# A change to a kernel

A Trainium2 kernel in Tile for eight cores. Each change is traced through the code before it is run; then its result is given, and at the end why.

## The inputs

From the reference program:

~~~python
kernel_name = 'mk_adj_preln_d2_adj_128_641b36'
def setup_float32(seed: int = 0):
    np.random.seed(seed)
    _w = jnp.asarray
    def _rec_inputs():
        import jax
        import jax.numpy as jnp
        _gk = jax.random.key(0)
        x = -0.003407 + 1.001 * jax.random.normal(jax.random.fold_in(_gk, 1), (3327, 128), jnp.float32)
        _a = jax.random.bernoulli(jax.random.fold_in(_gk, 2), 0.00961827, (3327, 3327))
        _a = jnp.logical_or(_a, jnp.swapaxes(_a, -1, -2))
        _a = jnp.logical_or(_a, jnp.eye(3327, dtype=bool))
        _af = _a.astype(jnp.float32)
        _af = _af * jax.random.uniform(jax.random.fold_in(_gk, 3), (3327, 3327), jnp.float32, 0.05, 1)
        adj = _af
        return x, adj
    x, adj = _rec_inputs()
    def _L0_gnn_setup():
        import jax, jax.numpy as jnp
        import numpy as np
        N = 1024
        IN_DIM = 128
        OUT_DIM = 128
        HEADS = 4
        def _gatv2_head(x, A_shape, w1, w2, a, Wlin):
            x1 = x @ w1
            x2 = x @ w2
            E = jax.nn.leaky_relu(x1[:, None, :] + x2[None, :, :], negative_slope=0.01)
            s = E @ a
            s = jnp.tanh(s / 8.0) * 8.0
            s = jnp.exp(s) * A_shape
            s = s / jnp.sum(s, axis=-1, keepdims=True)
            out = s @ x @ Wlin.T
            return jax.nn.leaky_relu(out, negative_slope=0.01)
        key = jax.random.key(0)
        ks = jax.random.split(key, 7)
        x = jax.random.normal(ks[0], (N, IN_DIM), dtype=jnp.float32)
        A_shape = jax.random.uniform(ks[1], (N, N), dtype=jnp.float32)
        w1 = jax.random.normal(ks[2], (HEADS, IN_DIM, OUT_DIM), dtype=jnp.float32)
        w2 = jax.random.normal(ks[3], (HEADS, IN_DIM, OUT_DIM), dtype=jnp.float32)
        a = jax.random.normal(ks[4], (HEADS, OUT_DIM), dtype=jnp.float32)
        Wlin = jax.random.normal(ks[5], (HEADS, OUT_DIM, IN_DIM), dtype=jnp.float32) * (1.0 / np.sqrt(IN_DIM))
        w = jax.random.normal(ks[6], (OUT_DIM * HEADS, OUT_DIM), dtype=jnp.float32)
        return {'x': x, 'A_shape': A_shape, 'w1': w1, 'w2': w2, 'a': a, 'Wlin': Wlin, 'w': w}
    _L0_gnn_all = _L0_gnn_setup()
    _L0_gnn_in = {k: v for k, v in _L0_gnn_all.items() if k in ('w1', 'w2', 'a', 'Wlin', 'w', )}
    del _L0_gnn_all
    def _L1_gnn_setup():
        import jax, jax.numpy as jnp
        import numpy as np
        N = 8192
        IN_DIM = 128
        OUT_DIM = 128
        EDGE_P = 0.002
        key = jax.random.key(0)
        k1, k2, k3, k4 = jax.random.split(key, 4)
        H = jax.random.normal(k1, (N, IN_DIM), dtype=jnp.float32)
        A = (jax.random.uniform(k2, (N, N)) < EDGE_P).astype(jnp.float32)
        limit = np.sqrt(6.0 / (IN_DIM + OUT_DIM)).astype(np.float32)
        W = jax.random.uniform(k3, (OUT_DIM, IN_DIM), minval=-limit, maxval=limit, dtype=jnp.float32)
        bound = 1.0 / np.sqrt(IN_DIM)
        b = jax.random.uniform(k4, (OUT_DIM,), minval=-bound, maxval=bound, dtype=jnp.float32)
        return {'H': H, 'A': A, 'W': W, 'b': b}
    _L1_gnn_all = _L1_gnn_setup()
    _L1_gnn_in = {k: v for k, v in _L1_gnn_all.items() if k in ('W', 'b', )}
    del _L1_gnn_all
    return {
        "x": x,
        "adj": adj,
        "L0_gnn_w1": _L0_gnn_in["w1"],
        "L0_gnn_w2": _L0_gnn_in["w2"],
        "L0_gnn_a": _L0_gnn_in["a"],
        "L0_gnn_Wlin": _L0_gnn_in["Wlin"],
        "L0_gnn_w": _L0_gnn_in["w"],
        "L1_gnn_W": _L1_gnn_in["W"],
        "L1_gnn_b": _L1_gnn_in["b"],
    }
def setup_inputs():
    return {k: jnp.asarray(v).astype(jnp.bfloat16) for k, v in setup_float32(0).items()}
~~~

## The kernel

This version passes the check below.

~~~python
import numpy as np
import ml_dtypes
import concourse.bass as bass
from concourse import mybir
dt = mybir.dt
OP = mybir.AluOpType
AF = mybir.ActivationFunctionType
BF = dt.bfloat16
F32 = dt.float32
PSUM = bass.MemoryType.PSUM
N = 3327
D = 128
H = 4
C = 104
NB = 32
R = 416
RT = 4
NP = 13
EPS = 1e-5
ALPHA = 0.01
def input_shard_spec():
    return {}
def bc(ap, axis, n):
    ap = ap.unsqueeze(axis)
    shape = list(ap.shape)
    shape[axis] = n
    return ap.broadcast_to(shape)
def kernel(tc, ins, outs):
    nc = tc.nc
    x, adj = ins["x"], ins["adj"]
    out = outs[0]
    pid = nc.partition_id()
    start = nc.snap(pid * R - ((pid + 7) // 8), min_val=0, max_val=N - R)
    ident_d = nc.inline_tensor(np.eye(128).astype(ml_dtypes.bfloat16), name="ident_c")
    with tc.tile_pool(name="keep", bufs=1) as K:
        ident = K.tile([128, 128], BF, name="ident")
        nc.sync.dma_start(out=ident[:], in_=ident_d[:, :])
        AT = K.tile([C, NB, R], BF, name="AT")
        h1 = K.tile([C, NB, D + 2], BF, name="h1")
        hT = K.tile([128, NB * C], BF, name="hT")
        hTo = K.tile([128, R], BF, name="hTo")
        xo = K.tile([C, RT, D], BF, name="xo")
        w1 = K.tile([128, H, D], BF, name="w1")
        w2 = K.tile([128, H, D], BF, name="w2")
        aT = K.tile([128, H], BF, name="aT")
        wlT = K.tile([128, H, D], BF, name="wlT")
        wo = K.tile([128, H, D], BF, name="wo")
        wgT = K.tile([128, D], BF, name="wgT")
        brow = K.tile([1, D], BF, name="brow")
        ones = K.tile([128, 128], BF, name="ones")
        dinv = K.tile([C, RT], F32, name="dinv")
        numN = K.tile([128, NP, D], BF, name="numN")
        nc.vector.memset(ones[:], 1.0)
        nc.vector.memset(h1[:, :, D:D + 2], 1.0)
        with tc.tile_pool(name="pro", bufs=1) as P, tc.tile_pool(name="prop", bufs=2, space=PSUM) as PP:
            xs = P.tile([C, NB + RT, D], BF, name="xs")
            nc.sync.dma_start(out=xs[:, 0:4, :], in_=x[0:R, :].rearrange("(b p) d -> p b d", p=C))
            nc.sync.dma_start(out=xs[:, 4:NB, :], in_=x[R - 1:N, :].rearrange("(b p) d -> p b d", p=C))
            nc.sync.dma_start(out=xs[:, NB:, :], in_=x[bass.ds(start, R), :].rearrange("(b p) d -> p b d", p=C))
            nc.scalar.dma_start(out=w2[:], in_=ins["L0_gnn_w2"][:, :, :].rearrange("h d f -> d h f"))
            nc.scalar.dma_start(out=w1[:], in_=ins["L0_gnn_w1"][:, :, :].rearrange("h d f -> d h f"))
            nc.scalar.dma_start(out=wo[:], in_=ins["L0_gnn_w"][:, :].rearrange("(h o) f -> o h f", o=D))
            nc.scalar.dma_start(out=brow[:], in_=ins["L1_gnn_b"][:].unsqueeze(0))
            wln = P.tile([128, H + 1, D], BF, name="wln")
            nc.scalar.dma_start(out=wln[:, 0:H, :], in_=ins["L0_gnn_Wlin"][:, :, :].rearrange("h o d -> o h d"))
            nc.scalar.dma_start(out=wln[:, H, :], in_=ins["L1_gnn_W"][:, :])
            an = P.tile([H, D], BF, name="an")
            nc.scalar.dma_start(out=an[:], in_=ins["L0_gnn_a"][:, :])
            An = P.tile([C, RT, NB * C], BF, name="An")
            nc.vector.memset(An[:, :, R:R + 1], 0.0)
            for t in range(RT):
                rows = adj[bass.ds(start + t * C, C), :]
                nc.sync.dma_start(out=An[:, t, 0:R], in_=rows[:, 0:R])
                nc.scalar.dma_start(out=An[:, t, R + 1:], in_=rows[:, R:N])
            nb = NB + RT
            st = P.tile([C, nb, 6], F32, name="st")
            mv = P.tile([C, nb, 2], F32, name="mv")
            rs = P.tile([C, nb], F32, name="rs")
            ve = P.tile([C, nb], F32, name="ve")
            nm = P.tile([C, nb], F32, name="nm")
            mh = P.tile([C, nb], F32, name="mh")
            nc.vector.memset(mh[:], -0.5)
            for b in range(nb):
                nc.vector.bn_stats(st[:, b, :], xs[:, b, :])
                nc.vector.bn_aggr(mv[:, b, :], st[:, b, :])
            nc.vector.tensor_scalar(ve[:], mv[:, :, 1], EPS, None, OP.add)
            nc.gpsimd.tensor_tensor(rs[:], ve[:], mh[:], OP.pow)
            nc.vector.scalar_tensor_tensor(nm[:], mv[:, :, 0], -1.0, rs[:], OP.mult, OP.mult)
            ho = P.tile([C, RT, D], BF, name="ho")
            for b in range(nb):
                dst = h1[:, b, 0:D] if b < NB else ho[:, b - NB, :]
                nc.vector.tensor_scalar(dst, xs[:, b, :], rs[:, b:b + 1], nm[:, b:b + 1], OP.mult, OP.add)
            nc.vector.tensor_scalar(h1[:, :, 0:D], h1[:, :, 0:D], 0.0, None, OP.max)
            nc.vector.tensor_scalar(ho[:], ho[:], 0.0, None, OP.max)
            nc.vector.tensor_copy(xo[:], xs[:, NB:, :])
            for q in range(4):
                ps = PP.tile([128, 8 * C], BF, name="ptr")
                for k in range(8):
                    nc.tensor.transpose(ps[:, k * C:(k + 1) * C], h1[:, 8 * q + k, 0:D], ident[0:C, 0:C])
                nc.scalar.copy(hT[:, 8 * q * C:8 * (q + 1) * C], ps[:])
            ps = PP.tile([128, 8 * C], BF, name="ptr")
            for k in range(RT):
                nc.tensor.transpose(ps[:, k * C:(k + 1) * C], ho[:, k, :], ident[0:C, 0:C])
            nc.scalar.copy(hTo[:], ps[:, 0:R])
            ps = PP.tile([128, (H + 1) * D], BF, name="ptr")
            for k in range(H + 1):
                nc.tensor.transpose(ps[:, k * D:(k + 1) * D], wln[:, k, :], ident[:])
            nc.scalar.copy(wlT[:], ps[:, 0:H * D])
            nc.scalar.copy(wgT[:], ps[:, H * D:])
            ps = PP.tile([128, H], BF, name="ptr")
            nc.tensor.transpose(ps[:], an[:], ident[0:H, 0:H])
            nc.scalar.copy(aT[:], ps[:])
            for q in range(NB // 2):
                ps = PP.tile([C, 2, R], BF, name="pat")
                for k in range(2):
                    for t in range(RT):
                        b = 2 * q + k
                        nc.tensor.transpose(ps[:, k, t * C:(t + 1) * C], An[:, t, b * C:(b + 1) * C], ident[0:C, 0:C])
                if q % 2:
                    nc.scalar.copy(AT[:, 2 * q:2 * q + 2, :], ps[:])
                else:
                    nc.vector.tensor_copy(AT[:, 2 * q:2 * q + 2, :], ps[:])
            pd = PP.tile([C, RT], F32, name="pd")
            for t in range(RT):
                for b in range(NB):
                    nc.tensor.matmul(pd[:, t:t + 1], AT[:, b, t * C:(t + 1) * C], ones[0:C, 0:1], start=(b == 0), stop=(b == NB - 1))
            dg = P.tile([C, RT], F32, name="dg")
            pos = P.tile([C, RT], F32, name="pos")
            dp = P.tile([C, RT], F32, name="dp")
            nc.vector.tensor_scalar(dg[:], pd[:], 1.0, None, OP.add)
            nc.vector.tensor_scalar(pos[:], dg[:], 0.0, None, OP.is_gt)
            nc.vector.tensor_tensor(dg[:], dg[:], pos[:], OP.mult)
            nc.vector.tensor_scalar(dp[:], pos[:], -1.0, 1.0, OP.mult, OP.add)
            nc.vector.tensor_tensor(dg[:], dg[:], dp[:], OP.add)
            nc.gpsimd.tensor_tensor(dp[:], dg[:], mh[:, 0:RT], OP.pow)
            nc.vector.tensor_tensor(dinv[:], dp[:], pos[:], OP.mult)
        dense_scores(tc, AT, h1, hT, hTo, w1, w2, aT, numN)
        layer_tail(tc, out, ident, AT, ones, xo, wlT, wo, wgT, brow, dinv, numN)
def dense_scores(tc, AT, h1, hT, hTo, w1, w2, aT, numN):
    nc = tc.nc
    with tc.tile_pool(name="fb", bufs=1) as P, tc.tile_pool(name="fbp", bufs=2, space=PSUM) as PP:
        x2T = P.tile([128, H, NB * C], BF, name="x2T")
        x1T = P.tile([128, H, R], F32, name="x1T")
        for h in range(H):
            ps = PP.tile([128, 512], F32, name="pfx")
            nc.tensor.matmul(ps[:, 0:R], w1[:, h, :], hTo[:], start=True, stop=True)
            nc.vector.tensor_copy(x1T[:, h, :], ps[:, 0:R])
            for q in range(8):
                ps = PP.tile([128, 512], F32, name="pfx")
                nc.tensor.matmul(ps[:, 0:R], w2[:, h, :], hT[:, q * R:(q + 1) * R], start=True, stop=True)
                nc.vector.tensor_copy(x2T[:, h, q * R:(q + 1) * R], ps[:, 0:R])
        with tc.For_i(0, NP, 1) as ip:
            ST = P.tile([C, NB, 128], BF, name="STf")
            with tc.For_i(0, 32, 1) as r:
                sc = PP.tile([C, H, NB], F32, name="pfs")
                th = P.tile([C, H, NB], F32, name="thf")
                for h in range(H):
                    b1 = P.tile([128, 1], F32, name="b1f")
                    nc.vector.tensor_copy(b1[:], x1T[:, h, bass.ds(ip * 32 + r, 1)])
                    z = P.tile([128, NB * C], BF, name="zf", bufs=2)
                    nc.scalar.activation(z[:], x2T[:, h, :], AF.Identity, bias=b1[:])
                    nc.vector.scalar_tensor_tensor(z[:], z[:], ALPHA, z[:], OP.mult, OP.max)
                    for b in range(NB):
                        nc.tensor.matmul(sc[:, h, b:b + 1], z[:, b * C:(b + 1) * C], aT[:, h:h + 1], start=True, stop=True)
                nc.scalar.activation(th[:], sc[:], AF.Tanh, scale=0.125)
                nc.scalar.activation(th[:], th[:], AF.Exp, scale=8.0)
                col = nc.snap((r // 16) * 64 + r % 16)
                for h in range(H):
                    nc.vector.tensor_tensor(ST[:, :, bass.ds(col + 16 * h, 1)],
                                            th[:, h, :].unsqueeze(2), AT[:, :, bass.ds(ip * 32 + r, 1)], OP.mult)
            pn = PP.tile([128, 512], F32, name="pfx")
            for b in range(NB):
                nc.tensor.matmul(pn[:, 0:D + 1], ST[:, b, :], h1[:, b, 0:D + 1], start=(b == 0), stop=(b == NB - 1))
            rc = P.tile([128, 1], F32, name="rcf")
            nc.vector.reciprocal(rc[:], pn[:, D:D + 1])
            nc.vector.tensor_scalar(numN[:, bass.ds(ip, 1), :].rearrange("p a d -> p (a d)"), pn[:, 0:D], rc[:], None, OP.mult)
def layer_tail(tc, out, ident, AT, ones, xo, wlT, wo, wgT, brow, dinv, numN):
    nc = tc.nc
    with tc.tile_pool(name="tail", bufs=1) as P, tc.tile_pool(name="tailp", bufs=2, space=PSUM) as PP:
        numT = P.tile([128, H, R], BF, name="numT")
        for q in range(2):
            n = 7 if q == 0 else 6
            ps = PP.tile([128, 7, 128], BF, name="pt")
            for k in range(n):
                nc.tensor.transpose(ps[:, k, :], numN[:, 7 * q + k, :], ident[:])
            dst = numT[:, :, q * 224:q * 224 + n * 32].rearrange("d h (k v i) -> d k v h i", v=2, i=16)
            src = ps[:, 0:n, :].rearrange("d k (v h i) -> d k v h i", v=2, h=H)
            for v in range(2):
                nc.vector.tensor_copy(dst[:, :, v], src[:, :, v])
        lh = P.tile([128, H, R], BF, name="lh")
        for h in range(H):
            ps = PP.tile([128, R], F32, name="po")
            nc.tensor.matmul(ps[:], wlT[:, h, :], numT[:, h, :], start=True, stop=True)
            zl = P.tile([128, R], F32, name="zl", bufs=2)
            nc.scalar.mul(zl[:], ps[:], ALPHA)
            nc.vector.tensor_tensor(lh[:, h, :], ps[:], zl[:], OP.max)
        px = PP.tile([C, RT, D], F32, name="px")
        for t in range(RT):
            for h in range(H):
                nc.tensor.matmul(px[:, t, :], lh[:, h, t * C:(t + 1) * C], wo[:, h, :], start=(h == 0), stop=(h == H - 1))
        xn = P.tile([C, RT, D], F32, name="xn")
        nc.vector.tensor_tensor(xn[:], px[:], xo[:], OP.add)
        st = P.tile([C, RT, 6], F32, name="st2")
        mv = P.tile([C, RT, 2], F32, name="mv2")
        ve = P.tile([C, RT], F32, name="ve2")
        rs = P.tile([C, RT], F32, name="rs2")
        nm = P.tile([C, RT], F32, name="nm2")
        mh = P.tile([C, RT], F32, name="mh2")
        nc.vector.memset(mh[:], -0.5)
        for t in range(RT):
            nc.vector.bn_stats(st[:, t, :], xn[:, t, :])
            nc.vector.bn_aggr(mv[:, t, :], st[:, t, :])
        nc.vector.tensor_scalar(ve[:], mv[:, :, 1], EPS, None, OP.add)
        nc.gpsimd.tensor_tensor(rs[:], ve[:], mh[:], OP.pow)
        nc.vector.scalar_tensor_tensor(nm[:], mv[:, :, 0], -1.0, rs[:], OP.mult, OP.mult)
        h2 = P.tile([C, RT, D], BF, name="h2")
        for t in range(RT):
            nc.scalar.activation(h2[:, t, :], xn[:, t, :], AF.Relu, bias=nm[:, t:t + 1], scale=rs[:, t:t + 1])
        ps = PP.tile([128, R], BF, name="pt")
        for t in range(RT):
            nc.tensor.transpose(ps[:, t * C:(t + 1) * C], h2[:, t, :], ident[0:C, 0:C])
        h2T = P.tile([128, R], BF, name="h2T")
        nc.vector.tensor_copy(h2T[:], ps[:])
        zs = P.tile([128, RT * D], BF, name="zs")
        nc.vector.memset(zs[:], 0.0)
        ph = PP.tile([C, RT, D], F32, name="px")
        for t in range(RT):
            nc.tensor.matmul(ph[:, t, :], h2T[:, t * C:(t + 1) * C], wgT[:], start=True, stop=False)
            nc.tensor.matmul(ph[:, t, :], ones[0:1, 0:C], brow[:], start=False, stop=True)
        for t in range(RT):
            nc.vector.tensor_scalar(zs[0:C, t * D:(t + 1) * D], ph[:, t, :], dinv[:, t:t + 1], None, OP.mult)
        za = P.tile([128, 8, RT * D], BF, name="za")
        with tc.collective(replica_groups=[list(range(8))], shared_outs=[za[:]], sems=1) as cc:
            (recv,) = cc.sems
            cc.remote_dma_broadcast_einops(za[:], zs[:], remote_sem=recv, repeat="R p f -> S p R f")
            cc.wait_inc(recv, 16, acquire=[za[:]])
        py = PP.tile([C, RT, D], F32, name="py")
        for t in range(RT):
            for b in range(NB):
                nc.tensor.matmul(py[:, t, :], AT[:, b, t * C:(t + 1) * C], za[0:C, b // 4, (b % 4) * D:(b % 4 + 1) * D],
                                 start=(b == 0), stop=(b == NB - 1))
        y = P.tile([C, RT, D], F32, name="y")
        yo = P.tile([128, RT * D], BF, name="yo")
        nc.vector.memset(yo[:], 0.0)
        nc.vector.tensor_tensor(y[:], py[:], zs[0:C, :].rearrange("p (t d) -> p t d", t=RT), OP.add)
        for t in range(RT):
            nc.scalar.activation(y[:, t, :], y[:, t, :], AF.Relu, scale=dinv[:, t:t + 1])
        nc.vector.tensor_tensor(yo[0:C, :].rearrange("p (t d) -> p t d", t=RT), y[:], xn[:], OP.add)
        ya = P.tile([128, 8, RT * D], BF, name="ya")
        with tc.collective(replica_groups=[list(range(8))], shared_outs=[ya[:]], sems=1) as cc:
            (recv,) = cc.sems
            cc.remote_dma_broadcast_einops(ya[:], yo[:], remote_sem=recv, repeat="R p f -> S p R f")
            cc.wait_inc(recv, 16, acquire=[ya[:]])
        yv = ya[0:C].rearrange("p r (t d) -> p (r t) d", d=D)
        nc.sync.dma_start(out=out[0:3 * C, :].rearrange("(b p) d -> p b d", p=C), in_=yv[:, 0:3, :])
        nc.scalar.dma_start(out=out[3 * C:R - 1, :], in_=yv[0:C - 1, 3, :])
        nc.sync.dma_start(out=out[R - 1:N, :].rearrange("(b p) d -> p b d", p=C), in_=yv[:, 4:NB, :])
~~~

## The check

Each version is built for the chip and then run in the instruction-level simulator with its race detector on. The run must end, and the outputs must be finite and agree with the reference within bounds. A version can fail by a data race, a semaphore race, a deadlock, NaN or inf, wrong values, a read of memory that it has not written, or a refusal by the build. The simulator fills memory that was never written with NaN and refuses most reads of bytes that still belong to an earlier tile. Tile gives a tile its slot at its first write; tiles of one tag take their slots in the order in which the code first writes them, while other ready work may be reordered; a deadlock over slots is found when the kernel is built. The race detector takes semaphore waits and drains, with what follows from them, as order. Queue order serves between TensorE's matmuls and transposes, except in the row-tile case below; on another engine it does not order a compute instruction's write after an earlier compute instruction's read, whatever the distance. It also counts as data races, when nothing orders them, two engines on one PSUM bank and 32-partition quadrant, reads included; two matmuls from different row tiles of one tiling mode into one bank and quadrant; and two Pool instructions in which different Q7 cores both read or both write the same 16 partitions, the cores being counted from each operand's start partition. A wait on an engine's compute instruction covers its earlier compute instructions. Most reads of SBUF or PSUM bytes last written under another tensor's name are refused, padding included.

## Change 1, to the kernel above

~~~diff
--- before.py
+++ after.py
@@ -18,6 +18,11 @@
 NP = 13
 EPS = 1e-5
 ALPHA = 0.01
+SEG = 13
+NSEG = 8
+CAP = 64
+NF = 56
+WX = H * D
 def input_shard_spec():
     return {}
 def bc(ap, axis, n):
@@ -32,115 +37,402 @@
     pid = nc.partition_id()
     start = nc.snap(pid * R - ((pid + 7) // 8), min_val=0, max_val=N - R)
     ident_d = nc.inline_tensor(np.eye(128).astype(ml_dtypes.bfloat16), name="ident_c")
+    wt = np.zeros((C, 248), np.float32)
+    for p in range(C):
+        wt[p, 120 + p // SEG] = 2.0 ** (p % SEG)
+    wt_d = nc.inline_tensor(wt.astype(ml_dtypes.bfloat16), name="wt_c")
+    mkd = nc.dram_tensor("mkd", [NB * NSEG, R], F32)
+    x1d = nc.dram_tensor("x1d", [R, WX], BF)
+    p1d = nc.dram_tensor("p1d", [R, NB * H], BF)
+    ljd = nc.dram_tensor("ljd", [NP, NB, 2, CAP], BF)
+    lid = nc.dram_tensor("lid", [NP, NB, 2, CAP], BF)
     with tc.tile_pool(name="keep", bufs=1) as K:
         ident = K.tile([128, 128], BF, name="ident")
-        nc.sync.dma_start(out=ident[:], in_=ident_d[:, :])
         AT = K.tile([C, NB, R], BF, name="AT")
         h1 = K.tile([C, NB, D + 2], BF, name="h1")
-        hT = K.tile([128, NB * C], BF, name="hT")
         hTo = K.tile([128, R], BF, name="hTo")
         xo = K.tile([C, RT, D], BF, name="xo")
         w1 = K.tile([128, H, D], BF, name="w1")
         w2 = K.tile([128, H, D], BF, name="w2")
         aT = K.tile([128, H], BF, name="aT")
+        a2 = K.tile([128, H, 2], BF, name="a2")
         wlT = K.tile([128, H, D], BF, name="wlT")
         wo = K.tile([128, H, D], BF, name="wo")
         wgT = K.tile([128, D], BF, name="wgT")
         brow = K.tile([1, D], BF, name="brow")
         ones = K.tile([128, 128], BF, name="ones")
+        onef = K.tile([128, 1], F32, name="onef")
         dinv = K.tile([C, RT], F32, name="dinv")
+        nnz = K.tile([1, 1], F32, name="nnz")
+        flag = K.tile([1, 1], dt.int32, name="flag")
+        cnt = K.tile([128, 2 * 4], F32, name="cnt")
+        prow = K.tile([128, 1], F32, name="prow")
+        idk = K.tile([128, 128], F32, name="idk")
         numN = K.tile([128, NP, D], BF, name="numN")
-        nc.vector.memset(ones[:], 1.0)
-        nc.vector.memset(h1[:, :, D:D + 2], 1.0)
-        with tc.tile_pool(name="pro", bufs=1) as P, tc.tile_pool(name="prop", bufs=2, space=PSUM) as PP:
-            xs = P.tile([C, NB + RT, D], BF, name="xs")
-            nc.sync.dma_start(out=xs[:, 0:4, :], in_=x[0:R, :].rearrange("(b p) d -> p b d", p=C))
-            nc.sync.dma_start(out=xs[:, 4:NB, :], in_=x[R - 1:N, :].rearrange("(b p) d -> p b d", p=C))
-            nc.sync.dma_start(out=xs[:, NB:, :], in_=x[bass.ds(start, R), :].rearrange("(b p) d -> p b d", p=C))
-            nc.scalar.dma_start(out=w2[:], in_=ins["L0_gnn_w2"][:, :, :].rearrange("h d f -> d h f"))
-            nc.scalar.dma_start(out=w1[:], in_=ins["L0_gnn_w1"][:, :, :].rearrange("h d f -> d h f"))
-            nc.scalar.dma_start(out=wo[:], in_=ins["L0_gnn_w"][:, :].rearrange("(h o) f -> o h f", o=D))
-            nc.scalar.dma_start(out=brow[:], in_=ins["L1_gnn_b"][:].unsqueeze(0))
-            wln = P.tile([128, H + 1, D], BF, name="wln")
-            nc.scalar.dma_start(out=wln[:, 0:H, :], in_=ins["L0_gnn_Wlin"][:, :, :].rearrange("h o d -> o h d"))
-            nc.scalar.dma_start(out=wln[:, H, :], in_=ins["L1_gnn_W"][:, :])
-            an = P.tile([H, D], BF, name="an")
-            nc.scalar.dma_start(out=an[:], in_=ins["L0_gnn_a"][:, :])
-            An = P.tile([C, RT, NB * C], BF, name="An")
-            nc.vector.memset(An[:, :, R:R + 1], 0.0)
-            for t in range(RT):
-                rows = adj[bass.ds(start + t * C, C), :]
-                nc.sync.dma_start(out=An[:, t, 0:R], in_=rows[:, 0:R])
-                nc.scalar.dma_start(out=An[:, t, R + 1:], in_=rows[:, R:N])
-            nb = NB + RT
-            st = P.tile([C, nb, 6], F32, name="st")
-            mv = P.tile([C, nb, 2], F32, name="mv")
-            rs = P.tile([C, nb], F32, name="rs")
-            ve = P.tile([C, nb], F32, name="ve")
-            nm = P.tile([C, nb], F32, name="nm")
-            mh = P.tile([C, nb], F32, name="mh")
-            nc.vector.memset(mh[:], -0.5)
-            for b in range(nb):
-                nc.vector.bn_stats(st[:, b, :], xs[:, b, :])
-                nc.vector.bn_aggr(mv[:, b, :], st[:, b, :])
-            nc.vector.tensor_scalar(ve[:], mv[:, :, 1], EPS, None, OP.add)
-            nc.gpsimd.tensor_tensor(rs[:], ve[:], mh[:], OP.pow)
-            nc.vector.scalar_tensor_tensor(nm[:], mv[:, :, 0], -1.0, rs[:], OP.mult, OP.mult)
-            ho = P.tile([C, RT, D], BF, name="ho")
-            for b in range(nb):
-                dst = h1[:, b, 0:D] if b < NB else ho[:, b - NB, :]
-                nc.vector.tensor_scalar(dst, xs[:, b, :], rs[:, b:b + 1], nm[:, b:b + 1], OP.mult, OP.add)
-            nc.vector.tensor_scalar(h1[:, :, 0:D], h1[:, :, 0:D], 0.0, None, OP.max)
-            nc.vector.tensor_scalar(ho[:], ho[:], 0.0, None, OP.max)
-            nc.vector.tensor_copy(xo[:], xs[:, NB:, :])
-            for q in range(4):
-                ps = PP.tile([128, 8 * C], BF, name="ptr")
+        with tc.tile_pool(name="xsp", bufs=1) as X:
+            XS = [[X.tile([128, 8, WX], BF, name=f"xs{v}{g}") for g in range(4)] for v in range(2)]
+            PL = [X.tile([128, 2, NB, H], BF, name=f"pl{v}") for v in range(2)]
+            with tc.tile_pool(name="pro", bufs=1) as P, tc.tile_pool(name="prop", bufs=2, space=PSUM) as PP:
+                prologue(tc, ins, start, P, PP, locals())
+            edge_scores(tc, AT, h1, a2, XS, PL, x1d, p1d, mkd, ljd, lid, ident, prow, idk, cnt, onef, nnz, flag, numN)
+        fl = nc.values_load(flag[0:1, 0:1], min_val=0, max_val=1)
+        with tc.If(fl != 0):
+            dense_scores(tc, ident, AT, h1, hTo, w1, w2, aT, numN)
+        layer_tail(tc, out, ident, AT, ones, xo, wlT, wo, wgT, brow, dinv, numN)
+def prologue(tc, ins, start, P, PP, v):
+    nc = tc.nc
+    x, adj = ins["x"], ins["adj"]
+    (ident, AT, h1, hTo, xo, w1, w2, aT, a2, wlT, wo, wgT, brow, ones, onef, dinv, nnz, prow, idk, XS, PL) = [
+        v[k] for k in "ident AT h1 hTo xo w1 w2 aT a2 wlT wo wgT brow ones onef dinv nnz prow idk XS PL".split()]
+    mkd, x1d = v["mkd"], v["x1d"]
+    An = P.tile([C, RT, NB * C], BF, name="An")
+    nc.vector.memset(An[:, :, R:R + 1], 0.0)
+    rows = adj[bass.ds(start, R), :].rearrange("(t p) c -> p t c", p=C)
+    nc.sync.dma_start(out=ident[:], in_=v["ident_d"][:, :])
+    nc.sync.dma_start(out=An[:, :, 0:R], in_=rows[:, :, 0:R])
+    nc.scalar.dma_start(out=An[:, :, R + 1:2 * R], in_=rows[:, :, R:2 * R - 1])
+    xs = P.tile([C, NB + RT, D], BF, name="xs")
+    nc.sync.dma_start(out=xs[:, 0:4, :], in_=x[0:R, :].rearrange("(b p) d -> p b d", p=C))
+    nc.scalar.dma_start(out=xs[:, 4:NB, :], in_=x[R - 1:N, :].rearrange("(b p) d -> p b d", p=C))
+    nc.sync.dma_start(out=xs[:, NB:, :], in_=x[bass.ds(start, R), :].rearrange("(b p) d -> p b d", p=C))
+    wt = P.tile([C, 248], BF, name="wt")
+    nc.sync.dma_start(out=wt[:], in_=v["wt_d"][:, :])
+    for q in range(1, 4):
+        eng = nc.sync if q % 2 else nc.scalar
+        eng.dma_start(out=An[:, :, 2 * R * q:2 * R * (q + 1)], in_=rows[:, :, 2 * R * q - 1:2 * R * (q + 1) - 1])
+    nc.sync.dma_start(out=w2[:], in_=ins["L0_gnn_w2"][:, :, :].rearrange("h d f -> d h f"))
+    nc.sync.dma_start(out=w1[:], in_=ins["L0_gnn_w1"][:, :, :].rearrange("h d f -> d h f"))
+    an = P.tile([H, D], BF, name="an")
+    nc.sync.dma_start(out=an[:], in_=ins["L0_gnn_a"][:, :])
+    wln = P.tile([128, H + 1, D], BF, name="wln")
+    nc.sync.dma_start(out=wln[:, 0:H, :], in_=ins["L0_gnn_Wlin"][:, :, :].rearrange("h o d -> o h d"))
+    nc.sync.dma_start(out=wln[:, H, :], in_=ins["L1_gnn_W"][:, :])
+    nc.sync.dma_start(out=wo[:], in_=ins["L0_gnn_w"][:, :].rearrange("(h o) f -> o h f", o=D))
+    nc.sync.dma_start(out=brow[:], in_=ins["L1_gnn_b"][:].unsqueeze(0))
+    nc.vector.memset(ones[:], 1.0)
+    nc.vector.memset(onef[:], 1.0)
+    nc.vector.memset(h1[:, :, D:D + 2], 1.0)
+    nc.gpsimd.iota(prow[:], [[0, 1]], base=0, channel_multiplier=1, allow_small_or_imprecise_dtypes=True)
+    nc.gpsimd.iota(idk[:], [[1, 128]], base=0, channel_multiplier=0, allow_small_or_imprecise_dtypes=True)
+    nc.vector.tensor_scalar(idk[:], idk[:], float(2 ** SEG), None, OP.mult)
+    mks = P.tile([128, 2, R], F32, name="mks")
+    pdeg = PP.tile([C, RT], F32, name="pd", bufs=1)
+    pcnt = PP.tile([1, R], F32, name="pcnt", bufs=1)
+    for half in range(2):
+        pm = PP.tile([128, R], F32, name="pm", bufs=1)
+        for qq in range(8):
+            q = half * 8 + qq
+            ps = PP.tile([C, 2, R], BF, name="pat", tag="pt")
+            for k in range(2):
+                for t in range(RT):
+                    b = 2 * q + k
+                    nc.tensor.transpose(ps[:, k, t * C:(t + 1) * C], An[:, t, b * C:(b + 1) * C], ident[0:C, 0:C])
+            nc.scalar.copy(AT[:, 2 * q:2 * q + 2, :], ps[:])
+            mk = P.tile([C, 2, R], BF, name="mk", bufs=4)
+            nc.vector.tensor_scalar(mk[:], AT[:, 2 * q:2 * q + 2, :], 0.0, None, OP.not_equal)
+            for k in range(2):
+                b = 2 * q + k
+                o = 120 - 8 * (b % 16)
+                nc.tensor.matmul(pm[:], wt[:, o:o + 128], mk[:, k, :], start=(b % 16 == 0), stop=(b % 16 == 15))
+                nc.tensor.matmul(pcnt[:], ones[0:C, 0:1], mk[:, k, :], start=(b == 0), stop=(b == NB - 1))
+        nc.vector.tensor_copy(mks[:, half, :], pm[:])
+        nc.sync.dma_start(out=mkd[half * 128:(half + 1) * 128, :], in_=mks[:, half, :])
+    nc.vector.reduce_sum(nnz[:], pcnt[:], axis=mybir.AxisListType.X)
+    nb = NB + RT
+    st = P.tile([C, nb, 6], F32, name="st")
+    mv = P.tile([C, nb, 2], F32, name="mv")
+    rs = P.tile([C, nb], F32, name="rs")
+    ve = P.tile([C, nb], F32, name="ve")
+    nm = P.tile([C, nb], F32, name="nm")
+    mh = P.tile([C, nb], F32, name="mh")
+    nc.vector.memset(mh[:], -0.5)
+    for b in range(nb):
+        nc.vector.bn_stats(st[:, b, :], xs[:, b, :])
+        nc.vector.bn_aggr(mv[:, b, :], st[:, b, :])
+    nc.vector.tensor_scalar(ve[:], mv[:, :, 1], EPS, None, OP.add)
+    nc.gpsimd.tensor_tensor(rs[:], ve[:], mh[:], OP.pow)
+    nc.vector.scalar_tensor_tensor(nm[:], mv[:, :, 0], -1.0, rs[:], OP.mult, OP.mult)
+    ho = P.tile([C, RT, D], BF, name="ho")
+    for b in range(nb):
+        dst = h1[:, b, 0:D] if b < NB else ho[:, b - NB, :]
+        nc.vector.tensor_scalar(dst, xs[:, b, :], rs[:, b:b + 1], nm[:, b:b + 1], OP.mult, OP.add)
+    nc.vector.tensor_scalar(ho[:], ho[:], 0.0, None, OP.max)
+    nc.vector.tensor_copy(xo[:], xs[:, NB:, :])
+    for q in range(4):
+        nc.vector.tensor_scalar(h1[:, 8 * q:8 * q + 8, 0:D], h1[:, 8 * q:8 * q + 8, 0:D], 0.0, None, OP.max)
+    ps = PP.tile([128, (H + 1) * D], BF, name="ptr", tag="pt")
+    for k in range(H + 1):
+        nc.tensor.transpose(ps[:, k * D:(k + 1) * D], wln[:, k, :], ident[:])
+    nc.scalar.copy(wlT[:].rearrange("p h d -> p (h d)"), ps[:, 0:H * D])
+    nc.scalar.copy(wgT[:], ps[:, H * D:])
+    ps = PP.tile([128, H], BF, name="ptr", tag="pt")
+    nc.tensor.transpose(ps[:], an[:], ident[0:H, 0:H])
+    nc.scalar.copy(aT[:], ps[:])
+    for k in range(2):
+        nc.scalar.copy(a2[:, :, k], ps[:])
+    wa = P.tile([128, 2, H], BF, name="wa")
+    for u, w in enumerate((w1, w2)):
+        wT = P.tile([128, H, D], BF, name="wT", bufs=2)
+        ps = PP.tile([128, H, D], BF, name="ptr", tag="pt")
+        for h in range(H):
+            nc.tensor.transpose(ps[:, h, :], w[:, h, :], ident[:])
+        nc.scalar.copy(wT[:], ps[:])
+        pa = PP.tile([128, H], F32, name="px2")
+        for h in range(H):
+            nc.tensor.matmul(pa[:, h:h + 1], wT[:, h, :], aT[:, h:h + 1], start=True, stop=True)
+        nc.scalar.mul(wa[:, u, :], pa[:], ALPHA)
+    ps = PP.tile([128, 8 * C], BF, name="ptr", tag="pt")
+    for k in range(RT):
+        nc.tensor.transpose(ps[:, k * C:(k + 1) * C], ho[:, k, :], ident[0:C, 0:C])
+    nc.scalar.copy(hTo[:], ps[:, 0:R])
+    x1 = P.tile([C, RT, WX], BF, name="x1")
+    p1 = P.tile([C, RT, NB, H], BF, name="p1")
+    for t in range(RT):
+        pw = PP.tile([C, 512], F32, name="px2")
+        nc.tensor.matmul(pw[:], hTo[:, t * C:(t + 1) * C], w1[:].rearrange("d h f -> d (h f)"), start=True, stop=True)
+        nc.scalar.copy(x1[:, t, :], pw[:])
+        pw = PP.tile([C, H], F32, name="px2")
+        nc.tensor.matmul(pw[:], hTo[:, t * C:(t + 1) * C], wa[:, 0, :], start=True, stop=True)
+        nc.vector.tensor_copy(p1[:, t, :, :], bc(pw[:], 1, NB))
+    nc.sync.dma_start(out=x1d[:, :].rearrange("(t p) f -> p t f", p=C), in_=x1[:])
+    p1d = v["p1d"]
+    nc.sync.dma_start(out=p1d[:, :].rearrange("(t p) f -> p t f", p=C), in_=p1[:].rearrange("p t b h -> p t (b h)"))
+    for q in range(4):
+        ps = PP.tile([128, 8 * C], BF, name="ptr", tag="pt")
+        for k in range(8):
+            nc.tensor.transpose(ps[:, k * C:(k + 1) * C], h1[:, 8 * q + k, 0:D], ident[0:C, 0:C])
+        hT = P.tile([128, 8 * C], BF, name="hTq", bufs=2)
+        nc.scalar.copy(hT[:], ps[:])
+        pl = PP.tile([C, 8, H], F32, name="pd2", bufs=1)
+        for k in range(8):
+            pw = PP.tile([C, 512], F32, name="px2")
+            nc.tensor.matmul(pw[:], hT[:, k * C:(k + 1) * C], w2[:].rearrange("d h f -> d (h f)"), start=True, stop=True)
+            if k % 2:
+                nc.scalar.copy(XS[0][q][0:C, k, :], pw[:])
+            else:
+                nc.vector.tensor_copy(XS[0][q][0:C, k, :], pw[:])
+            nc.tensor.matmul(pl[:, k, :], hT[:, k * C:(k + 1) * C], wa[:, 1, :], start=True, stop=True)
+        nc.sync.dma_start(out=XS[1][q][0:C, :, :], in_=XS[0][q][0:C, :, :])
+        for u in range(2):
+            for w in range(2):
+                nc.vector.tensor_copy(PL[u][0:C, w, 8 * q:8 * q + 8, :], pl[:])
+    for t in range(RT):
+        for b in range(NB):
+            nc.tensor.matmul(pdeg[:, t:t + 1], AT[:, b, t * C:(t + 1) * C], ones[0:C, 0:1], start=(b == 0), stop=(b == NB - 1))
+    dg = P.tile([C, RT], F32, name="dg")
+    pos = P.tile([C, RT], F32, name="pos")
+    dp = P.tile([C, RT], F32, name="dp")
+    nc.vector.tensor_scalar(dg[:], pdeg[:], 1.0, None, OP.add)
+    nc.vector.tensor_scalar(pos[:], dg[:], 0.0, None, OP.is_gt)
+    nc.vector.tensor_tensor(dg[:], dg[:], pos[:], OP.mult)
+    nc.vector.tensor_scalar(dp[:], pos[:], -1.0, 1.0, OP.mult, OP.add)
+    nc.vector.tensor_tensor(dg[:], dg[:], dp[:], OP.add)
+    nc.gpsimd.tensor_tensor(dp[:], dg[:], mh[:, 0:RT], OP.pow)
+    nc.vector.tensor_tensor(dinv[:], dp[:], pos[:], OP.mult)
+def edge_scores(tc, AT, h1, a2, XS, PL, x1d, p1d, mkd, ljd, lid, ident, prow, idk, cnt, onef, nnz, flag, numN):
+    nc = tc.nc
+    with (tc.tile_pool(name="em", bufs=1, reuse_waits="tile") as P,
+          tc.tile_pool(name="ez", bufs=2, space=PSUM) as PZ,
+          tc.tile_pool(name="eo", bufs=1, space=PSUM) as PO):
+        ioJ = P.tile([128, C, NB], BF, name="ioJ")
+        ioI = P.tile([128, 16, NB], BF, name="ioI")
+        nc.gpsimd.iota(ioJ[:], [[1, C], [0, NB]], base=0, channel_multiplier=0, allow_small_or_imprecise_dtypes=True)
+        nc.gpsimd.iota(ioI[:], [[1, 16], [0, NB]], base=C, channel_multiplier=0, allow_small_or_imprecise_dtypes=True)
+        JE = P.tile([128, NP + 1, NB], BF, name="JE")
+        IE = P.tile([128, NP + 1, NB], BF, name="IE")
+        def compact(tl):
+            n = len(tl)
+            i32 = dt.int32
+            tag = lambda s: dict(name=s + str(n))
+            F = P.tile([128, n, NF], F32, **tag("F"))
+            CF = P.tile([128, n, NF], F32, **tag("CF"))
+            Y = P.tile([128, n, 6, 16], F32, **tag("Y"))
+            X2 = P.tile([128, n, 16], F32, **tag("X2"))
+            FC = P.tile([128, n, CAP], F32, **tag("FC"))
+            for u, t in enumerate(tl):
+                np_ = min(2, NP - 2 * t) * 64
+                mk = P.tile([128, 128], F32, name="cmk", bufs=2)
+                if np_ < 128:
+                    nc.vector.memset(mk[np_:, :], 0.0)
+                for q in range(np_ // 64):
+                    for w in range(2):
+                        a = (2 * t + q) * 32 + w * 16
+                        p0 = q * 64 + w * 32
+                        nc.sync.dma_start(out=mk[p0:p0 + 32, :].rearrange("p (s i) -> p s i", i=16),
+                                          in_=mkd[:, a:a + 16].rearrange("(b s) i -> b s i", s=NSEG))
+                ky = P.tile([128, 128], F32, name="ckey", bufs=2)
+                nc.vector.scalar_tensor_tensor(ky[:], mk[:], 0.0, idk[:], OP.is_gt, OP.mult)
+                nc.vector.tensor_tensor(ky[:], ky[:], mk[:], OP.add)
+                for r in range(NF // 8):
+                    f8 = F[:, u, 8 * r:8 * r + 8]
+                    nc.vector.max(f8, ky[:])
+                    if r + 1 < NF // 8:
+                        nc.vector.match_replace(ky[:], f8, ky[:], 0.0)
+            sh = [128, n, NF]
+            ki = P.tile(sh, i32, **tag("ki"))
+            mf = P.tile(sh, F32, **tag("mf"))
+            d16 = P.tile(sh, F32, **tag("d16"))
+            eb = P.tile(sh, i32, **tag("eb"))
+            p2 = P.tile(sh, F32, **tag("p2"))
+            rem = P.tile(sh, F32, **tag("rem"))
+            K2 = P.tile(sh, F32, **tag("K2"))
+            TT, TS, STT = nc.vector.tensor_tensor, nc.vector.tensor_scalar, nc.vector.scalar_tensor_tensor
+            def split(key, ki, mf, d16):
+                nc.vector.tensor_copy(ki, key)
+                TS(ki, ki, 2 ** SEG - 1, None, OP.bitwise_and)
+                nc.vector.tensor_copy(mf, ki)
+                TT(d16, key, mf, OP.subtract)
+                TS(d16, d16, 16.0 / 2 ** SEG, -126.0, OP.mult, OP.add)
+            def top(mf, d16, eb, p2, code):
+                TS(eb, mf.bitcast(i32), 23, None, OP.logical_shift_right)
+                TS(p2.bitcast(i32), mf.bitcast(i32), 0x7F800000, None, OP.bitwise_and)
+                TT(code, d16, eb, OP.add)
+                STT(code, mf, 0.0, code, OP.is_gt, OP.mult)
+            split(F[:], ki[:], mf[:], d16[:])
+            top(mf[:], d16[:], eb[:], p2[:], CF[:])
+            TT(rem[:], mf[:], p2[:], OP.subtract)
+            TT(K2[:], F[:], p2[:], OP.subtract)
+            STT(K2[:], rem[:], 0.0, K2[:], OP.is_gt, OP.mult)
+            for u in range(n):
+                nc.vector.max(X2[:, u, 0:8], K2[:, u, :])
+                nc.vector.match_replace(K2[:, u, :], X2[:, u, 0:8], K2[:, u, :], 0.0)
+                nc.vector.max(X2[:, u, 8:16], K2[:, u, :])
+            sx = [128, n, 16]
+            kx = P.tile(sx, i32, **tag("kx"))
+            mx = P.tile(sx, F32, **tag("mx"))
+            dx = P.tile(sx, F32, **tag("dx"))
+            ex = P.tile(sx, i32, **tag("ex"))
+            px = P.tile(sx, F32, **tag("px"))
+            split(X2[:], kx[:], mx[:], dx[:])
+            for lv in range(5):
+                top(mx[:], dx[:], ex[:], px[:], Y[:, :, 1 + lv, :])
+                if lv < 4:
+                    TT(mx[:], mx[:], px[:], OP.subtract)
+            nc.vector.tensor_copy(FC[:, :, 0:40], CF[:, :, 0:40])
+            nc.vector.tensor_copy(Y[:, :, 0, :], CF[:, :, 40:56])
+            for u in range(n):
+                yv = Y[:, u].rearrange("p a b -> p (a b)")
+                for r in range(3):
+                    f8 = FC[:, u, 40 + 8 * r:48 + 8 * r]
+                    nc.vector.max(f8, yv)
+                    if r < 2:
+                        nc.vector.match_replace(yv, f8, yv, 0.0)
+            sc = [128, n, CAP]
+            ci = P.tile(sc, i32, **tag("ci"))
+            lo = P.tile(sc, i32, **tag("lo"))
+            sg = P.tile(sc, i32, **tag("sg"))
+            lj = P.tile(sc, BF, **tag("lj"))
+            li = P.tile(sc, BF, **tag("li"))
+            vd = P.tile(sc, BF, **tag("vd"))
+            TS(ci[:], FC[:], 1.0, None, OP.subtract)
+            TS(lo[:], ci[:], 15, None, OP.bitwise_and)
+            TS(sg[:], ci[:], 8, None, OP.logical_shift_right)
+            STT(lj[:], sg[:], float(SEG), lo[:], OP.mult, OP.add)
+            TS(ci[:], ci[:], 4, 15, OP.logical_shift_right, OP.bitwise_and)
+            TS(li[:], ci[:], float(C), None, OP.add)
+            for u, t in enumerate(tl):
+                TS(vd[:, u, :], FC[:, u, :], 0.5, 0.0, OP.is_gt, OP.add, accum_out=cnt[:, t:t + 1])
+                for q in range(min(2, NP - 2 * t)):
+                    a = 2 * t + q
+                    for w in range(2):
+                        p0 = q * 64 + w * 32
+                        nc.gpsimd.dma_start(out=ljd[a, :, w, :], in_=lj[p0:p0 + 32, u, :])
+                        nc.gpsimd.dma_start(out=lid[a, :, w, :], in_=li[p0:p0 + 32, u, :])
+                for src, dst in ((lj, JE), (li, IE)):
+                    pt = PO.tile([128, 2, NB], BF, name="misc")
+                    for q in range(min(2, NP - 2 * t)):
+                        for w in range(2):
+                            p0 = q * 64 + w * 32
+                            nc.tensor.transpose(pt[w * 64:w * 64 + 64, q, :], src[p0:p0 + 32, u, :], ident[p0:p0 + 32, p0:p0 + 32])
+                    m = min(2, NP - 2 * t)
+                    nc.vector.tensor_copy(dst[:, 2 * t:2 * t + m, :], pt[:, 0:m, :])
+        def group(ip):
+            OH = P.tile([128, NB, 2, CAP], BF, name="OH", bufs=2)
+            ohf = OH[:].rearrange("p b v s -> p (b v s)")
+            nc.gpsimd.dma_start(out=ohf[0:C], in_=ljd[ip].rearrange("b v s -> (b v s)").partition_broadcast(C))
+            nc.gpsimd.dma_start(out=ohf[C:C + 16], in_=lid[ip].rearrange("b v s -> (b v s)").partition_broadcast(16))
+            nc.vector.tensor_scalar(ohf[0:C + 16], ohf[0:C + 16], prow[0:C + 16], None, OP.is_equal)
+            pl = PL[ip % 2]
+            for w in range(2):
+                a = ip * 32 + w * 16
+                nc.sync.dma_start(out=pl[C:C + 16, w].rearrange("p b h -> p (b h)"), in_=p1d[a:a + 16, :])
+            for g in range(4):
+                for w in range(2):
+                    a = ip * 32 + w * 16
+                    nc.sync.dma_start(out=XS[w][g][C:C + 16, :, :], in_=bc(x1d[a:a + 16, :], 1, 8))
+            OJ = P.tile([128, C, NB], BF, name="OJ", bufs=2)
+            OI = P.tile([128, 16, NB], BF, name="OI", bufs=2)
+            nc.vector.tensor_tensor(OJ[:], bc(JE[:, ip, :], 1, C), ioJ[:], OP.is_equal)
+            nc.vector.tensor_tensor(OI[:], bc(IE[:, ip, :], 1, 16), ioI[:], OP.is_equal)
+            psc = PO.tile([128, NB, 2, H], F32, name="psc")
+            for g in range(4):
                 for k in range(8):
-                    nc.tensor.transpose(ps[:, k * C:(k + 1) * C], h1[:, 8 * q + k, 0:D], ident[0:C, 0:C])
-                nc.scalar.copy(hT[:, 8 * q * C:8 * (q + 1) * C], ps[:])
-            ps = PP.tile([128, 8 * C], BF, name="ptr")
-            for k in range(RT):
-                nc.tensor.transpose(ps[:, k * C:(k + 1) * C], ho[:, k, :], ident[0:C, 0:C])
-            nc.scalar.copy(hTo[:], ps[:, 0:R])
-            ps = PP.tile([128, (H + 1) * D], BF, name="ptr")
-            for k in range(H + 1):
-                nc.tensor.transpose(ps[:, k * D:(k + 1) * D], wln[:, k, :], ident[:])
-            nc.scalar.copy(wlT[:], ps[:, 0:H * D])
-            nc.scalar.copy(wgT[:], ps[:, H * D:])
-            ps = PP.tile([128, H], BF, name="ptr")
-            nc.tensor.transpose(ps[:], an[:], ident[0:H, 0:H])
-            nc.scalar.copy(aT[:], ps[:])
-            for q in range(NB // 2):
-                ps = PP.tile([C, 2, R], BF, name="pat")
-                for k in range(2):
-                    for t in range(RT):
-                        b = 2 * q + k
-                        nc.tensor.transpose(ps[:, k, t * C:(t + 1) * C], An[:, t, b * C:(b + 1) * C], ident[0:C, 0:C])
-                if q % 2:
-                    nc.scalar.copy(AT[:, 2 * q:2 * q + 2, :], ps[:])
-                else:
-                    nc.vector.tensor_copy(AT[:, 2 * q:2 * q + 2, :], ps[:])
-            pd = PP.tile([C, RT], F32, name="pd")
-            for t in range(RT):
-                for b in range(NB):
-                    nc.tensor.matmul(pd[:, t:t + 1], AT[:, b, t * C:(t + 1) * C], ones[0:C, 0:1], start=(b == 0), stop=(b == NB - 1))
-            dg = P.tile([C, RT], F32, name="dg")
-            pos = P.tile([C, RT], F32, name="pos")
-            dp = P.tile([C, RT], F32, name="dp")
-            nc.vector.tensor_scalar(dg[:], pd[:], 1.0, None, OP.add)
-            nc.vector.tensor_scalar(pos[:], dg[:], 0.0, None, OP.is_gt)
-            nc.vector.tensor_tensor(dg[:], dg[:], pos[:], OP.mult)
-            nc.vector.tensor_scalar(dp[:], pos[:], -1.0, 1.0, OP.mult, OP.add)
-            nc.vector.tensor_tensor(dg[:], dg[:], dp[:], OP.add)
-            nc.gpsimd.tensor_tensor(dp[:], dg[:], mh[:, 0:RT], OP.pow)
-            nc.vector.tensor_tensor(dinv[:], dp[:], pos[:], OP.mult)
-        dense_scores(tc, AT, h1, hT, hTo, w1, w2, aT, numN)
-        layer_tail(tc, out, ident, AT, ones, xo, wlT, wo, wgT, brow, dinv, numN)
-def dense_scores(tc, AT, h1, hT, hTo, w1, w2, aT, numN):
+                    b = 8 * g + k
+                    nc.tensor.matmul(psc[:, b, :, :], OH[0:C + 16, b].rearrange("p v s -> p (v s)"), pl[0:C + 16, :, b, :], start=True, stop=False)
+                for h in range(H):
+                    pz = PZ.tile([128, 8, 2, CAP], F32, name="pz")
+                    for k in range(8):
+                        for w in range(2):
+                            nc.tensor.matmul(pz[:, k, w, :], XS[w][g][0:C + 16, k, h * D:(h + 1) * D], OH[0:C + 16, 8 * g + k, w, :], start=True, stop=True)
+                    Rt = P.tile([128, 8, 128], BF, name="Rt", bufs=4)
+                    src = pz[:].rearrange("p k v s -> p k (v s)")
+                    if (4 * g + h) % 8 == 7:
+                        nc.vector.tensor_scalar(Rt[:], src, 1.0 - ALPHA, 0.0, OP.mult, OP.max)
+                    else:
+                        nc.scalar.activation(Rt[:], src, AF.Relu, scale=1.0 - ALPHA)
+                    for k in range(8):
+                        nc.tensor.matmul(psc[:, 8 * g + k, :, h], Rt[:, k, :], a2[:, h, :], start=False, stop=(h == H - 1))
+            th = P.tile([128, H, NB], F32, name="th", bufs=2)
+            se = P.tile([128, H, NB], BF, name="se", bufs=2)
+            for w in range(2):
+                e = slice(64 * w, 64 * w + 64)
+                nc.scalar.activation(th[e], psc[e, :, w, :].rearrange("e b h -> e h b"), AF.Tanh, scale=0.125)
+            nc.scalar.activation(se[:], th[:], AF.Exp, scale=8.0)
+            T = P.tile([128, H, 16, NB], BF, name="T", bufs=2)
+            nc.vector.tensor_tensor(T[:], bc(OI[:], 1, H), bc(se[:], 2, 16), OP.mult)
+            Tf = T[:].rearrange("e h i b -> e (h i) b")
+            pn = PO.tile([128, D + 1], F32, name="misc")
+            for g in range(4):
+                ST = P.tile([C, 8, 2, H, 16], BF, name="ST", bufs=4)
+                for w in range(2):
+                    e = slice(64 * w, 64 * w + 64)
+                    pst = PO.tile([C, 8, H * 16], F32, name="pst", bufs=2)
+                    for k in range(8):
+                        nc.tensor.matmul(pst[:, k, :], OJ[e, :, 8 * g + k], Tf[e, :, 8 * g + k], start=True, stop=True)
+                    a = ip * 32 + w * 16
+                    nc.vector.tensor_tensor(ST[:, :, w], pst[:].rearrange("j k (h i) -> j k h i", h=H),
+                                            bc(AT[:, 8 * g:8 * g + 8, a:a + 16], 2, H), OP.mult)
+                for k in range(8):
+                    b = 8 * g + k
+                    nc.tensor.matmul(pn[:], ST[:, k].rearrange("j v h i -> j (v h i)"), h1[:, b, 0:D + 1], start=(b == 0), stop=(b == NB - 1))
+            rc = P.tile([128, 1], F32, name="rc", bufs=2)
+            nc.vector.reciprocal(rc[:], pn[:, D:D + 1])
+            nc.vector.tensor_scalar(numN[:, ip, :], pn[:, 0:D], rc[:], None, OP.mult)
+        nc.vector.memset(cnt[:], 0.0)
+        compact([0])
+        group(0)
+        compact([1, 2, 3])
+        group(1)
+        compact([4, 5, 6])
+        for ip in range(2, NP):
+            group(ip)
+        vs = P.tile([128, 1], F32, name="vs")
+        nc.vector.reduce_sum(vs[:], cnt[:], axis=mybir.AxisListType.X)
+        pf = PO.tile([1, 1], F32, name="misc")
+        nc.tensor.matmul(pf[:], vs[:], onef[:], start=True, stop=True)
+        fd = P.tile([1, 1], F32, name="fd")
+        nc.vector.tensor_tensor(fd[:], nnz[:], pf[:], OP.not_equal)
+        nc.vector.tensor_copy(flag[:], fd[:])
+def dense_scores(tc, ident, AT, h1, hTo, w1, w2, aT, numN):
     nc = tc.nc
     with tc.tile_pool(name="fb", bufs=1) as P, tc.tile_pool(name="fbp", bufs=2, space=PSUM) as PP:
         x2T = P.tile([128, H, NB * C], BF, name="x2T")
         x1T = P.tile([128, H, R], F32, name="x1T")
+        hT = P.tile([128, NB * C], BF, name="hT")
+        for b in range(NB):
+            pt = PP.tile([128, C], BF, name="pft")
+            nc.tensor.transpose(pt[:], h1[:, b, 0:D], ident[0:C, 0:C])
+            nc.vector.tensor_copy(hT[:, b * C:(b + 1) * C], pt[:])
         for h in range(H):
             ps = PP.tile([128, 512], F32, name="pfx")
             nc.tensor.matmul(ps[:, 0:R], w1[:, h, :], hTo[:], start=True, stop=True)
~~~

### Trace

1. Hunks in order.
 - Constants: `SEG`=13, `NSEG`=8, `CAP`=64, `NF`=56, `WX`=512.
 - `kernel`: adds the DRAM scratch tensors `mkd`, `x1d`, `p1d`, `ljd`, `lid`, eight `XS` tiles and two `PL` tiles, plus `flag`, `cnt`, `prow`, `idk`. `dense_scores` now runs under `tc.If(fl != 0)`.
 - `prologue`: reworked loads, bit-mask matmuls into `pm`, an edge count in `pcnt`, `x1`/`p1` to DRAM, and `XS`/`PL` filled for partitions 0..103.
 - `edge_scores`: `compact` packs the edge lists; `group` scores 32 rows from one-hot matmuls; PSUM tags `pz`, `misc`, `psc`, `pst`.
 - `dense_scores`: rebuilds `hT` from `h1`.

2. Does PSUM fit? Prologue: `pd` 1, `pcnt` 1 (416*4 = 1664 B), `pm` 1, `pt` 2 (2*416*2 = 1664 B), `px2` 2, `pd2` 1. That is 8 banks. Edge pools: `pz` is 8*2*64*4 = 4096 B, so 2 banks times 2 = 4; `misc` 1; `psc` 32*2*4*4 = 1024 B, 1; `pst` 8*64*4 = 2048 B, times 2 = 2. Again exactly 8.

3. Does SBUF fit? `keep` is about 46 KB, and `XS` with `PL` is 66,560 B. The `em` pool holds `ioJ`/`ioI`/`JE`/`IE` 9,472, compact tiles 4,192*(1+3) = 16,768, `cmk`/`ckey` 2,048, `OH` 16,384, `OJ` 13,312, `OI` 2,048, `Rt` 8,192, `th`/`se` 1,536, `T` 8,192 and `ST` 8,192. The total is near 199 KB, about 194 KiB, against 208 KiB usable. The prologue pool, near 61 KB, is gone by then.

4. Are the padded operands fully written? `XS[v][g]` is read on 0..119: 0..103 come from the prologue copies and the `XS[1]` DMA, 104..119 from `x1d` at each group. `PL` is the same through `p1d`. `OH` rows 0..103 come from `ljd` and 104..119 from `lid`, and `prow[0:C + 16]` covers both. For t = 6 only 64 partitions exist, and `nc.vector.memset(mk[np_:, :], 0.0)` fills 64..127, so the keys there are zero. `JE[:, 13]` is never read, because ip stops at 12.

5. Slots of `pst`: does a row-tile conflict arise? `OJ[e, ...]` has e = 0..63 or 64..127, two row tiles. Each g allocates w=0 then w=1, and a later `pst` tile takes a slot only after VectorE has read the tile that held it. Each bank therefore sees the other row tile only behind that read, which waited for the earlier matmuls. This closes.

6. The same question for the list transposes in `compact`. The lines are `pt = PO.tile([128, 2, NB], BF, name="misc")` and `nc.tensor.transpose(pt[w * 64:w * 64 + 64, q, :], src[p0:p0 + 32, u, :], ident[p0:p0 + 32, p0:p0 + 32])` with `p0 = q * 64 + w * 32`. First trip, `compact([0])`, t=0, src `lj`, min(2, 13) = 2:
 - q=0, w=0: input partitions 0..31, output 0..63, bytes 0..63 of the bank;
 - q=0, w=1: input 32..63, output 64..127;
 - q=1, w=0: input 64..95, output 0..63, bytes 64..127;
 - q=1, w=1: input 96..127, output 64..127.
 The contraction is 32 rows and the output 64 partitions, so all four share one tiling mode. The first and third start at row tiles 0 and 64, yet write quadrants 0 and 1 of one bank; the second and fourth start at rows 32 and 96, and both write quadrants 2 and 3.

7. Does something order them? All four sit on TensorE and write disjoint bytes, so there is no data dependency and no intervening reader; the sole consumer, `nc.vector.tensor_copy(dst[:, 2 * t:2 * t + m, :], pt[:, 0:m, :])`, comes after all four. Tile leaves two TensorE instructions with queue order only. The Trainium skill's PSUM page states that different row tiles cannot access one bank at the same time, that software must synchronise them, and that overlap raises a collision or loses sums. Disjoint columns do not help, since the hazard is per bank and quadrant. The suspicion stands: an unordered pair exists on the first tile, for both `lj` and `li`, and for every t from 0 to 5. Only t=6 has one q and escapes.

8. Accumulation in `psc`: does each column keep its partial sum? For g=0, eight matmuls with `start=True, stop=False` write b=0..7, eight fp32 columns each, all in one bank. The PSUM page says the first-matmul flag clears the written-bits of the whole 2 KiB bank over the quadrants written. The start at b=1 clears the bits of b=0, and so on; after b=7 only its own eight columns are set. Next comes `psc[:, 8 * g + k, :, h], Rt[:, k, :], a2[:, h, :], start=False`. For k=0 the bits are clear, so it overwrites, and the linear term from `pl` (ALPHA times the two dot products) is lost. For k=7 it adds. At g=3, b=24..30 lose the term likewise. The scores of seven blocks in eight thus lack the 0.01-weighted part. That is a second fault, a finite one; whether it exceeds the bound is not computed.

9. `pdeg` and `pcnt` share the pool with `pm`, but each has its own bank. `pdeg` closes one column's group before the next start, so clearing bits harms nothing. `pl[:, k, :]` in the prologue is a lone start-stop matmul per column range. Both close.

10. `misc` reuse: `pn` in `group(0)` follows `compact([0])`, then `compact([1, 2, 3])` takes the slot after the reads of `pn`. Writes go in code order, so no slot cycle shows. The `n`-suffixed tags separate n=1 from n=3, and the second n=3 call reuses single slots in order.

11. Operand legality: GpSimd works on SBUF in `iota` and `pow`. bf16 PSUM outputs occur only for transposes. `psc[e, :, w, :]` is read in `th[e]` by ScalarE from a 64-aligned start. The DRAM round trips through `mkd`, `ljd` and `x1d` rely on Tile's tracking of those tensors, which the printed lines do not settle.

12. Weighing. The four transposes into `misc` from row tiles 0/64 and 32/96 share bank and quadrant with no wait between, on every schedule, and `compact([0])` runs before any score is summed. The `psc` loss comes later. The forecast is a data race reported at the list transposes; wrong values are the next candidate.

Verdict before the run: it fails with a data race (chance of passing: 6 in 100).

### Result

The version failed with a data race.

~~~text
concourse.bass_interp.WorkerRaceCondition: Worker process crashed during simulation: 1 (exit code 1), 2 (exit code 1), 3 (exit code 1), 4 (exit code 1), 5 (exit code 1), 6 (exit code 1), 7 (exit code 1), 8 (exit code 1)
Worker 1 raised bass_rust.PsumBankConflict: PSUM bank conflict (core 0): PE WRITE(misc_1147) and the earlier PE WRITE(misc_1147) both use PSUM bank 4, partitions 0-31, and nothing orders them: the earlier instruction is PE instruction #902 and engine PE is only synchronized with PE instructions through #900. PSUM collision: two Tensor Engine matmuls from different row tiles (stationary operands at SBUF partitions 0 and 64, tiling mode 32x64) write the same PSUM bank quadrant (partitions 0-63 and 0-63) without ordering. The PE array runs different row tiles of one tiling mode concurrently; on t [cut]
Prior Instruction I-1148 :  PE Matmult wait:S[Activation_88]>=50 out=[dt.bfloat16@misc_1147_set:[[64, 64], [1, 32]]] in=[dt.bfloat16@ident_150_set:[[128, 32], [1, 32]], dt.bfloat16@lj1_1129_set:[[64, 32], [1, 64]]] start_tensor_calc=True stop_tensor_calc=True is_transpose=True tile_size=(32, 64) tile_position=(0, 0) ldweights=False  layer=timed_kernel
Current Instruction I-1150 :  PE Matmult out=[dt.bfloat16@misc_1147_set+32:[[64, 64], [1, 32]]] in=[dt.bfloat16@ident_150_set+8256:[[128, 32], [1, 32]], dt.bfloat16@lj1_1129_set+4096:[[64, 32], [1, 64]]] start_tensor_calc=True stop_tensor_calc=True is_transpose=True tile_size=(32, 64) tile_position=(64, 0) ldweights=False  layer=timed_kernel
Prior Instruction Traceback:
File "kernel.py", line 77, in kernel
edge_scores(tc, AT, h1, a2, XS, PL, x1d, p1d, mkd, ljd, lid, ident, prow, idk, cnt, onef, nnz, flag, numN)
File "kernel.py", line 412, in edge_scores
compact([0])
File "kernel.py", line 346, in compact
~~~

## Trying a fix

Steps 6 and 7 found it: I-1148 (q=0, w=0) and I-1150 (q=1, w=0) write misc_1147 from row tiles 0 and 64. Each q needs its own filled-and-copied tile, freeing no extra bank. The psc slip of step 8 is mended at its start flag.

~~~diff
--- before.py
+++ after.py
@@ -340,11 +340,10 @@
                         nc.gpsimd.dma_start(out=lid[a, :, w, :], in_=li[p0:p0 + 32, u, :])
                 for src, dst in ((lj, JE), (li, IE)):
-                    pt = PO.tile([128, 2, NB], BF, name="misc")
                     for q in range(min(2, NP - 2 * t)):
+                        pt = PO.tile([128, NB], BF, name="misc")
                         for w in range(2):
                             p0 = q * 64 + w * 32
-                            nc.tensor.transpose(pt[w * 64:w * 64 + 64, q, :], src[p0:p0 + 32, u, :], ident[p0:p0 + 32, p0:p0 + 32])
-                    m = min(2, NP - 2 * t)
-                    nc.vector.tensor_copy(dst[:, 2 * t:2 * t + m, :], pt[:, 0:m, :])
+                            nc.tensor.transpose(pt[w * 64:w * 64 + 64, :], src[p0:p0 + 32, u, :], ident[p0:p0 + 32, p0:p0 + 32])
+                        nc.vector.tensor_copy(dst[:, 2 * t + q, :], pt[:])
         def group(ip):
             OH = P.tile([128, NB, 2, CAP], BF, name="OH", bufs=2)
@@ -369,5 +368,5 @@
                 for k in range(8):
                     b = 8 * g + k
-                    nc.tensor.matmul(psc[:, b, :, :], OH[0:C + 16, b].rearrange("p v s -> p (v s)"), pl[0:C + 16, :, b, :], start=True, stop=False)
+                    nc.tensor.matmul(psc[:, b, :, :], OH[0:C + 16, b].rearrange("p v s -> p (v s)"), pl[0:C + 16, :, b, :], start=(b == 0), stop=False)
                 for h in range(H):
                     pz = PZ.tile([128, 8, 2, CAP], F32, name="pz")
~~~

Within one tile the two transposes write different quadrants; with one misc slot, the next tile waits for the VectorE copy, which waited for both. Banks stay at 8. In psc, b=0 clears the bank once, and each later column is overwritten at first and then added to. The remaining risk is a fault in the untested groups, such as the DRAM lists or the pst row tiles, whose slot reuse also waits for VectorE reads. A pass is more likely than not. Chance of passing: 72 in 100.

The patched version stopped with an error in the simulator.

~~~text
concourse.bass_interp.WorkerFailure: Worker process crashed during simulation: 1 (exit code 1), 2 (exit code 1), 3 (exit code 1), 4 (exit code 1), 5 (exit code 1), 6 (exit code 1), 7 (exit code 1), 8 (exit code 1)
Worker 1 raised RuntimeError: I-1291: start=False matmul into psc_1181 outside an open accumulation group in that PSUM bank (none started, already stopped, or the data belongs to another group): missing start=True?
(The other workers' errors are in this exception's `raised`, and on stderr.)
~~~

### A second try, on top of the first

The first fault is gone: all four transposes ran and psc was reached. The patch fell short: start=(b == 0) made one group of the bank, but stop=(h == H - 1) still closes it too early. Assuming that each tile and each instruction takes one number, psc_1181 is followed by eight pl matmuls, 1182 to 1189. Each h then takes 27 numbers: pz, 16 matmuls, Rt, its evacuation and eight psc matmuls. For h=3 the psc matmuls are 1290 to 1297. I-1290 (k=0) would thus stop the group and I-1291 (k=1), with start=False, would find it stopped, which the message lists among its three readings. The repair has to close the group once, at the last of the 128 Rt matmuls: h=3 with b=31. Restoring the 32 starts would lose the linear terms again.

~~~diff
--- before.py
+++ after.py
@@ -381,5 +381,5 @@
                         nc.scalar.activation(Rt[:], src, AF.Relu, scale=1.0 - ALPHA)
                     for k in range(8):
-                        nc.tensor.matmul(psc[:, 8 * g + k, :, h], Rt[:, k, :], a2[:, h, :], start=False, stop=(h == H - 1))
+                        nc.tensor.matmul(psc[:, 8 * g + k, :, h], Rt[:, k, :], a2[:, h, :], start=False, stop=(h == H - 1 and 8 * g + k == NB - 1))
             th = P.tile([128, H, NB], F32, name="th", bufs=2)
             se = P.tile([128, H, NB], BF, name="se", bufs=2)
~~~

Each psc tile now has one start at b=0 and one stop at g=3, h=3, k=7, and both Tanh reads come after it, so no start=False matmul lies outside the group. No tile or byte is added. What remains is that the rest of group and the flag have not run yet. A pass is likelier than not. Chance of passing: 77 in 100.

The patched version passed the check.

The pass confirms both repairs together in the simulator, and the patched version was not run on a chip. The second run shows only that psc was reached once `pt` was filled and copied per q. The patch cures the fault. It gives up filling q=1 before q=0 is copied. w=0 and w=1 still share a bank from different row tiles, in separate quadrants, which the check accepts but AWS's per-bank wording does not.

## Why change 1 failed

The deciding rule stands in the Trainium skill's PSUM page: matmuls from different row tiles of one tiling mode into one bank and quadrant collide, and software must order them. Before the change, no transpose or matmul of the kernel read from any start partition but 0, so no second row tile existed. The fault is real on a chip: the same page reports an error, or silently wrong sums, for such matmuls. This kernel on a chip is not run.

The second run stopped in `psc`, in the code as the first try had left it. In change 1 each block has its own start and its own `stop=(h == H - 1)`; `start=(b == 0)` made the whole bank one group and left the stops as they were. No run shows whether the simulator would have accepted the flags of change 1. Here the simulator keeps one open accumulation group in the bank of `psc`, and a `start=False` matmul outside it is refused. With the start at b=0 alone, the bank therefore needs one stop, at the last matmul. The two flags differ on a chip. By that page, a repeated start clears the bits of the whole bank and loses partial sums, while the closing flag has no observable effect, so the early stop alone would do no harm there. The second try's line by itself therefore only quiets the check; what changes on a chip is the first try's work on `pt` and on the start.

The trace in hindsight. Steps 6 and 7 decided it; both hold. Recounted: eight banks in both PSUM phases, 4,192 bytes per compact unit, about 61 KB in the prologue pool. Step 8's lost term holds by the PSUM page for 28 of 32 blocks, but no run tested it, since the first try removed the repeated starts before `psc` was reached. What the first try did not follow is the stop flag: once the bank is one group, `stop=(h == H - 1)` comes true 32 times in it. Step 11 rested on Tile's tracking of the DRAM scratch; the pass of the patched version speaks for it in the simulator only.

To carry over. When small transposes or matmuls read operands from several start partitions into one PSUM tile, list each one's row tile, tiling mode, bank and quadrants: different row tiles of one tiling mode in one bank and quadrant need an order between them even when their columns are disjoint. Where partial sums in disjoint columns interleave in one bank and quadrant, set the start only on the first matmul there; the simulator also wants the stop only on the last.
